# A change to a kernel

A Trainium2 kernel in raw Bass. Each change is traced through the code before it is run; then its result is given, and at the end why.

## The inputs

From the reference program:

~~~python
kernel_name = 'mk_conv_seq_d1_conv_nhwc256_r4_7c1208'
~~~

The reference program's inputs, by name, type and shape:

~~~text
x: float32 [32, 56, 56, 64]
L0_conv_norm1_w: float32 [64]
L0_conv_norm1_b: float32 [64]
L0_conv_qkv_w: float32 [192, 64]
L0_conv_proj_w: float32 [64, 64]
L0_conv_proj_b: float32 [64]
L0_conv_cpb_w1: float32 [128, 2]
L0_conv_cpb_b1: float32 [128]
L0_conv_cpb_w2: float32 [8, 128]
L0_conv_h_times: float32 []
L0_conv_pow_para: float32 []
L0_conv_ws_scalar: float32 []
L0_conv_ws_scalar2: float32 []
L0_conv_norm2_w: float32 [64]
L0_conv_norm2_b: float32 [64]
L0_conv_fc1_w: float32 [256, 64]
L0_conv_fc1_b: float32 [256]
L0_conv_fc2_w: float32 [64, 256]
L0_conv_fc2_b: float32 [64]
~~~

## The kernel

This version passes the check below. Parts that the changes do not touch are left out, as marked.

~~~python
from contextlib import ExitStack
import numpy as np
import concourse.bass as bass
from concourse import mybir
F32 = mybir.dt.float32
F16 = mybir.dt.float16
ACT = mybir.ActivationFunctionType
ALU = mybir.AluOpType
AX_X = mybir.AxisListType.X
WIN = 7
N = WIN * WIN
SHIFT = 3
HEADS = 8
D = 8
C = HEADS * D
HID = 4 * C
PAIRS = 4
W0 = 64
R = W0 + N
RM = R + 8
T = PAIRS * 2 * N
UP = 2 * PAIRS
UT = 2 * T
HT = UT // 2
HK = HEADS * N
TABLE = (2 * WIN - 1) ** 2
TCH = (TABLE + 1) // 2
DATA = 4 * D
VC = 2 * D + 2
EPS = 1e-5
U = 8
RING = 4
LAG = 4
FIRST = 7
def swin_block(nc, x, norm1_w, norm1_b, wqk_T, wv_T, proj_wT, proj_b, cpb_w1T, cpb_b1, cpb_w2T, h_times,
               pow_para, ws_scalar, ws_scalar2, norm2_w, norm2_b, fc1_wT, fc1_b, fc2_wT, fc2_b,
               c_ident, c_onehot, c_keys, c_lopart, c_diag, c_shift, c_grid, out):
    NSB = x.shape[0]
    ctx = ExitStack()
    with ctx:
        def sb(name, shape, dt=F32):
            return ctx.enter_context(nc.sbuf_tensor(name, shape, dt))
        def ps(name, shape):
            return ctx.enter_context(nc.psum_tensor(name, shape, F32))
        def sem(name):
            return ctx.enter_context(nc.semaphore(name))
        ident = sb("ident", [128, 128])
        onehot = sb("onehot", [TCH, 2, N, 128])
        grid = sb("grid", [2, TABLE])
        keys = sb("keys", [128, N], F16)
        lopart = sb("lopart", [128, 1])
        diag = sb("diag", [RM, 2 * 4, N], F16)
        shiftw = sb("shiftw", [RM, 4, 3, N], F16)
        n1w, n1b, n2w, n2b, fc2b = (sb(name, [2 * C, 1]) for name in ("n1w", "n1b", "n2w", "n2b", "fc2b"))
        projb = sb("projb", [R, C])
        wqk = sb("wqk", [2 * C, 2 * C])
        wv = sb("wv", [2 * C, 2, 4 * D])
        wproj = sb("wproj", [2 * C, C])
        w1 = sb("w1", [2 * C, HID])
        w2 = sb("w2", [128, 2, C])
        b1 = sb("b1", [128, 2])
        cpbw1 = sb("cpbw1", [2, 128])
        cpbb1 = sb("cpbb1", [128, 1])
        cpbw2 = sb("cpbw2", [128, HEADS])
        scal = sb("scal", [2, 4])
        st = sb("st", [2, 12, 4])
        tab = sb("tab", [2, 6, TABLE])
        hidden = sb("hidden", [128, 2 * TCH])
        tbs = sb("tbs", [TCH, 2, HEADS])
        mhalf = sb("mhalf", [R, UP])
        bias_t = sb("bias_t", [128, HEADS, N])
        bias_hi = sb("bias_hi", [128, HEADS, N], F16)
        bias_rows = sb("bias_rows", [128, HEADS, N], F16)
# ... lines 74 to 84 left out
        qp = [[sb(f"qp{n}{b}", [128, HEADS, T], F16) for b in range(2)] for n in range(2)]
        kp = [[sb(f"kp{n}{b}", [128, HEADS, T], F16) for b in range(2)] for n in range(2)]
        vx = [sb(f"vx{r}", [R, 16, 4, VC]) for r in range(RING)]
        nm = [sb(f"nm{n}", [RM, 2 * 4], F16) for n in range(LAG)]
        nmd = [sb(f"nmd{n}", [RM, 2 * 4, N], F16) for n in range(LAG)]
        pT = [sb(f"pT{n}", [R, 2, 4, N]) for n in range(LAG)]
        rec = sb("rec", [R, 4 * PAIRS, 2])
        on = sb("on", [R, UP, C])
# ... lines 93 to 104 left out
        parts = nc.dram_tensor("parts", [RING, 2, 2, 2, D, HEADS, T], F16, kind="Internal").ap()
        S = ps("S", [128, 512])
        ST = ps("ST", [128, 2, 512])
        O = ps("O", [128, 512])
        M = ps("M", [128, 4, 512])
        c_in = sem("c_in")
        c_zero = sem("c_zero")
        c_chain = sem("c_chain")
        c_ready = sem("c_ready")
        c_act = sem("c_act")
        c_pool = sem("c_pool")
        c_pe = sem("c_pe")
# ... lines 117 to 162 left out
        N_IN = 31
        ZEROED = 11
        C_ABS, C_POW, C_TAB, C_HID, C_TBS = 3, 13, 18, 19, 22
        def on_chip(u):
            return not isinstance(u, int) or 0 <= u < NSB
        def later(u, k=1):
            return not isinstance(u, int) or u >= k
        def rounds(eng, body):
            for i in range(-3, FIRST):
                body(i, i % 4)
            last = FIRST + 4 * ((NSB - 3 - FIRST) // 4)
            with eng.Fori(FIRST, last - 3, 4) as i:
                for t in range(4):
                    body(i + t, (FIRST + t) % 4)
            for i in range(last, NSB + 4):
                body(i, i % 4)
        def at_unit(i, k, back):
            return i + (k - back) // U, (k - back) % U
        def loaded(u, r):
            return 8 * u + 32 - 8 * (r % RING)
        block = ctx.enter_context(nc.Block())
        @block.sync
        def _(sp):
            ins = [(ident[:], c_ident), (onehot[:, 0], c_onehot[0]), (onehot[:, 1], c_onehot[1]),
                   (keys[:], c_keys), (lopart[:], c_lopart), (diag[:], c_diag), (shiftw[:], c_shift), (grid[:], c_grid),
                   (n1w[:], norm1_w), (n1b[:], norm1_b), (n2w[:], norm2_w), (n2b[:], norm2_b),
                   (projb[:], proj_b), (fc2b[:], fc2_b), (w2[:], fc2_wT), (b1[:], fc1_b), (cpbw1[:], cpb_w1T),
                   (cpbb1[:], cpb_b1), (cpbw2[:], cpb_w2T), (scal[:, 0:1], h_times), (scal[:, 1:2], ws_scalar),
                   (scal[:, 2:3], ws_scalar2), (scal[:, 3:4], pow_para)]
            for h in range(2):
                rows = slice(C * h, C * h + C)
                ins += [(wqk[rows], wqk_T), (wproj[rows], proj_wT), (w1[rows], fc1_wT), (wv[rows], wv_T)]
            for dst, src in ins:
                sp.dma_start(dst, src).then_inc(c_in, 16)
            sp.wait_ge(c_zero, ZEROED)
            sp.wait_ge(c_ready, 1)
            def held(value):
                return value if isinstance(value, int) else sp.snap(value)
            def load(u, r):
                src, used = [x[u, w] for w in range(2)], held(u - RING + 1)
                if later(u, RING):
                    sp.wait_ge(s_xres, used)
                for w in range(2):
                    sp.dma_start(xin[r % RING][W0 * w:W0 * w + N], src[w]).then_inc(s_x[r % RING], 16)
            def store(u, r):
                dst, made = [out[u, w] for w in range(2)], held(u + 1)
                sp.wait_ge(s_res, made)
                for w in range(2):
                    sp.dma_start(dst[w], res[r % 2][W0 * w:W0 * w + N].rearrange("n (a c) -> n a c", c=C)
                                 ).then_inc(s_out[r % 2], 16)
            def write_parts(u, r):
                sp.wait_ge(s_lo, u + 1)
                for b in range(2):
                    for qk in range(2):
                        sp.dma_start(parts[r % RING, b, qk].rearrange("s d h t -> (d h) s t"),
                                     hl[C * qk:C * qk + C, :, b].rearrange("m s a t -> m s (a t)")).then_inc(s_parts[b], 16)
            def read_parts(u, r, b):
                if b == 0 and later(u, 2):
                    sp.wait_ge(s_sh, U * u - U)
                sp.wait_ge(s_parts[b], 32 * u + 32)
                q, k, landed = qp[r % 2][b], kp[r % 2][b], s_q[r % 2][b]
                both = [parts[r % RING, b, qk].rearrange("s d h t -> (s d) h t") for qk in range(2)]
                sp.dma_start(q[0:2 * D], both[0]).then_inc(landed, 16)
                sp.dma_start(k[0:2 * D], both[1]).then_inc(landed, 16)
                sp.dma_start(q[2 * D:4 * D], both[0]).then_inc(landed, 16)
                sp.dma_start(k[2 * D:3 * D], parts[r % RING, b, 1, 1]).then_inc(landed, 16)
                sp.dma_start(k[3 * D:4 * D], parts[r % RING, b, 1, 0]).then_inc(landed, 16)
            def body(i, m):
                a, n, g = i + 1, i + 3, i - 4
                if on_chip(n):
                    load(n, m + 3)
                if on_chip(g):
                    store(g, m)
                if on_chip(a):
                    write_parts(a, m + 1)
                    read_parts(a, m + 1, 0)
                    read_parts(a, m + 1, 1)
            rounds(sp, body)
            for r in range(2):
                sp.wait_ge(s_out[r], 16 * NSB)
        @block.gpsimd
        def _(pool):
            for r in range(RING):
                nc.gpsimd.memset(xin[r][:], 0.0).then_inc(c_zero, 1)
            for r in range(LAG):
                nc.gpsimd.memset(nmd[r][:], 0.0).then_inc(c_zero, 1)
            nc.gpsimd.memset(mT[:], 0.0).then_inc(c_zero, 1)
            nc.gpsimd.memset(on[:], 0.0).then_inc(c_zero, 1)
            nc.gpsimd.memset(mhalf[:], -0.5).then_inc(c_zero, 1)
            pool.wait_ge(c_zero, ZEROED)
            pool.wait_ge(c_in, 16 * N_IN)
            pool.wait_ge(c_chain, C_POW)
            nc.gpsimd.tensor_tensor(tab[:, 4, :], tab[:, 3, :], tab[:, 5, :], ALU.pow).then_inc(c_pool, 1)
            def shift_rows(u, j):
                g = U * u + j
                pool.wait_ge(s_nm, g + 1)
                if later(u) or j >= LAG:
                    pool.wait_ge(s_sh, g + 1 - LAG)
# ... lines 261 to 284 left out
            def ln2_rows(u):
# ... lines 286 to 288 left out
                nc.gpsimd.tensor_tensor(z1[:], z0[:], rstd2[:].unsqueeze(2).broadcast_to([R, UP, C]),
                                        ALU.mult).then_inc(s_z1, 1)
            def body(i, m):
                f, n, d = i + 2, i + 3, i - 2
                for k in range(U):
                    if k == 0 and on_chip(i):
                        keep_residual(i, m)
                    if on_chip(i):
                        shift_rows(i, k)
                    if k == 1 and on_chip(f):
                        ln1_rows(f)
                    if k == 4 and on_chip(d):
                        ln2_rstd(d)
                        ln2_rows(d)
                    if k == 7 and on_chip(n):
                        ln1_rstd(n)
            rounds(pool, body)
        @block.scalar
        def _(act):
            act.wait_ge(c_chain, C_ABS)
            nc.scalar.activation(st[:, 2, 0:3], st[:, 1, 0:3], ACT.Exp, scale=-1.0).then_inc(c_act, 1)
            nc.scalar.activation(st[:, 3, 0:1], scal[:, 3:4], ACT.Exp, scale=-1.0).then_inc(c_act, 1)
            act.wait_ge(c_act, 2)
            nc.scalar.activation(st[:, 4, 0:3], st[:, 2, 0:3], ACT.Ln, bias=1.0).then_inc(c_act, 1)
            act.wait_ge(c_ready, 1)
            def square1(u):
                act.wait_ge(s_y0, u + 1)
                if later(u):
                    act.wait_ge(s_ss1, u)
                nc.scalar.activation(sq1[:], y0[:], ACT.Square).then_inc(s_sq1, 1)
            def high_parts(u):
# ... lines 320 to 323 left out
                nc.scalar.activation(hl[:, 0].rearrange("m b a t -> m a b t"),
                                     M[:, 0:2, 0:HT].rearrange("m a (b t) -> m a b t", b=2), ACT.Copy).then_inc(s_hi, 1)
            def place_v(u, r):
                act.wait_ge(s_vp, u + 1)
                dst = vx[r % RING][:].rearrange("n s h f -> n (s h) f")
                for e in range(2):
# ... lines 330 to 356 left out
            def evac_m(u):
# ... lines 358 to 360 left out
                nc.scalar.activation(mT[:, :, 0:N], M[:, 2, 0:HT].rearrange("c (w n) -> c w n", n=N),
                                     ACT.Identity, bias=fc2b[:, 0:1]).then_inc(s_mT, 1)
            def body(i, m):
                a, n, c, d, e = i + 1, i + 3, i - 1, i - 2, i - 3
                for k in range(U):
                    if k == 0 and on_chip(a):
                        high_parts(a)
                    if k == 1 and on_chip(a):
                        place_v(a, m + 1)
                    u, j = at_unit(i, k, 2)
                    if on_chip(u):
                        exp(u, j)
                    if k == 0 and on_chip(d):
                        square2(d)
                    if k == 2 and on_chip(e):
                        gelu(e, 0)
                        gelu(e, 1)
                    if k == 3 and on_chip(n):
                        square1(n)
                    if k == 4 and on_chip(c):
                        evac_oT(c)
                    if k == 5 and on_chip(e):
                        evac_m(e)
            rounds(act, body)
        @block.vector
        def _(dve):
            steps = [0]
            def then(ins):
                steps[0] += 1
                ins.then_inc(c_chain, 1)
                dve.wait_ge(c_chain, steps[0])
            V = nc.vector
            dve.wait_ge(c_in, 16 * N_IN)
            then(V.tensor_scalar(st[:, 0, 0:3], scal[:, 0:3], -1.0, None, ALU.mult))
            then(V.tensor_tensor(st[:, 1, 0:3], scal[:, 0:3], st[:, 0, 0:3], ALU.max))
            then(V.tensor_scalar(st[:, 5, 0:3], scal[:, 0:3], 0.0, None, ALU.max))
            dve.wait_ge(c_act, 3)
            then(V.tensor_tensor(st[:, 6, 0:3], st[:, 5, 0:3], st[:, 4, 0:3], ALU.add))
            then(V.tensor_scalar(st[:, 7, 0:1], st[:, 3, 0:1], 1.0, None, ALU.add))
            then(V.reciprocal(st[:, 8, 0:1], st[:, 7, 0:1]))
            then(V.reciprocal(st[:, 9, 0:1], st[:, 6, 2:3]))
            then(V.tensor_scalar(tab[:, 0, :], grid[:], st[:, 6, 0:1], None, ALU.mult))
            then(V.tensor_scalar(tab[:, 1, :], tab[:, 0, :], -1.0, None, ALU.mult))
            then(V.tensor_tensor(tab[:, 2, :], tab[:, 0, :], tab[:, 1, :], ALU.max))
            then(V.tensor_scalar(tab[:, 3, :], tab[:, 2, :], st[:, 6, 1:2], 1e-6, ALU.mult, ALU.add))
            then(V.tensor_scalar(tab[:, 1, :], tab[:, 0, :], 0.0, None, ALU.mult))
            then(V.tensor_scalar(tab[:, 5, :], tab[:, 1, :], st[:, 8, 0:1], None, ALU.add))
            then(V.tensor_scalar(tab[:, 1, :], tab[:, 0, :], 0.0, None, ALU.is_lt))
            then(V.tensor_scalar(tab[:, 2, :], tab[:, 0, :], 0.0, None, ALU.is_gt))
            then(V.tensor_tensor(tab[:, 0, :], tab[:, 2, :], tab[:, 1, :], ALU.subtract))
            dve.wait_ge(c_pool, 1)
            then(V.tensor_tensor(tab[:, 2, :], tab[:, 0, :], tab[:, 4, :], ALU.mult))
            then(V.tensor_scalar(tab[:, 1, :], tab[:, 2, :], st[:, 9, 0:1], None, ALU.mult))
            dve.wait_ge(c_pe, 1)
            then(V.tensor_scalar(hidden[:, 0:TABLE], M[:, 0, 0:TABLE], cpbb1[:, 0:1], 0.0, ALU.add, ALU.max))
            dve.wait_ge(c_pe, 3)
            then(V.memset(tbs[:], 0.0))
            then(V.tensor_copy(tbs[:, 0, :], M[0:TCH, 1, 0:HEADS]))
            then(V.tensor_copy(tbs[0:TABLE - TCH, 1, :], M[0:TABLE - TCH, 1, 8:8 + HEADS]))
            dve.wait_ge(c_pe, 4)
            flat = "p h q -> p (h q)"
            then(V.tensor_copy(bias_t[:].rearrange(flat), S[:, 0:HK]))
            then(V.tensor_copy(bias_hi[:], bias_t[:]))
            then(V.scalar_tensor_tensor(bias_rows[:], bias_hi[:], lopart[:, 0:1], bias_t[:], ALU.mult, ALU.add))
            for n in range(2):
                for b in range(2):
                    for h in range(HEADS):
                        then(V.tensor_copy(qp[n][b][:, h, :].rearrange("p (w q) -> p w q", q=N),
                                           bias_rows[:, h, :].unsqueeze(1).broadcast_to([128, 8, N])))
                    then(V.tensor_copy(kp[n][b][:].rearrange("p h (w k) -> p (h w) k", k=N),
                                       keys[:].unsqueeze(1).broadcast_to([128, 64, N])))
            then(V.tensor_scalar(wqk[:, 0:C], wqk[:, 0:C], float(D) ** -0.5, None, ALU.mult))
            for r in range(RING):
                then(V.memset(vx[r][:], 0.0))
                then(V.memset(vx[r][0:N, :, :, 2 * D:2 * D + 1], 1.0))
                then(V.memset(vx[r][W0:W0 + N, :, :, 2 * D + 1:2 * D + 2], 1.0))
            then(V.memset(S[:], -1.0))
            then(V.memset(ST[:], 0.0))
            dve.wait_ge(c_zero, ZEROED)
            V.memset(O[:], 1.0).then_inc(c_ready, 1)
            dve.wait_ge(c_ready, 1)
            def ln1_sum(u, r):
                dve.wait_ge(s_x[r % RING], loaded(u, r))
                V.tensor_reduce(sum1[:], xin[r % RING][:], AX_X, ALU.add).then_inc(s_sum1, 1)
            def ln1_center(u, r):
                dve.wait_ge(s_sum1, u + 1)
# ... lines 447 to 515 left out
            def result(u, r):
# ... lines 517 to 519 left out
                V.tensor_tensor(res[r % 2][:], M[0:R, 3, :], xres[r % RING][:].rearrange("r p c -> r (p c)"),
                                ALU.add).then_inc(s_res, 1)
            def body(i, m):
                a, f, n, c, d, e, g = i + 1, i + 2, i + 3, i - 1, i - 2, i - 3, i - 4
                for k in range(U):
# ... lines 525 to 557 left out
        def _(pe):
            MM = nc.tensor.matmul
            pe.wait_ge(c_in, 16 * N_IN)
            pe.wait_ge(c_chain, C_TAB)
            MM(M[:, 0, 0:TABLE], cpbw1[:], tab[:, 1, :], start=True, stop=True).then_inc(c_pe, 1)
            pe.wait_ge(c_chain, C_HID)
            for ch in range(2):
                rows = min(TCH, TABLE - ch * TCH)
                MM(M[0:rows, 1, 8 * ch:8 * ch + HEADS], hidden[:, ch * TCH:ch * TCH + rows], cpbw2[:],
                   start=True, stop=True).then_inc(c_pe, 1)
            pe.wait_ge(c_chain, C_TBS)
            for q in range(N):
                for ch in range(2):
                    mm = MM(S[:, 0:HK].rearrange("k (h n) -> k h n", n=N)[:, :, q], onehot[:, ch, q, :], tbs[:, ch, :],
                            start=(ch == 0), stop=(ch == 1))
            mm.then_inc(c_pe, 1)
            pe.wait_ge(c_ready, 1)
            def span(j):
                return T // 2 * (j % 2) + 2 * N * ((j % 4) // 2)
            def variant(r, j):
                return 2 * (r % 4 == 3 and j >= 4) + (j % 4 == 3)
            def scores(u, r, j):
# ... lines 580 to 584 left out
                q, key, v = qp[r % 2][b], kp[r % 2][b], variant(r, j)
# ... lines 586 to 708 left out
            def turn_back(u):
                pe.wait_ge(s_mT, u + 1)
                src = mT[:].rearrange("c w n -> c (w n)")
                for q in range(4):
                    mm = nc.tensor.transpose(M[0:R, 3, 2 * C * q:2 * C * q + 2 * C], src[:, 2 * W0 * q:2 * W0 * q + R],
                                             ident[:])
                mm.then_inc(s_mo, 1)
            def body(i, m):
                a, f, c, d, e, g = i + 1, i + 2, i - 1, i - 2, i - 3, i - 4
                for k in range(U):
# ... lines 719 to 754 left out
def shape_constants():
    ident = np.eye(128, dtype=np.float32)
    co = np.stack(np.meshgrid(np.arange(WIN), np.arange(WIN), indexing="ij")).reshape(2, -1)
    rel = co[:, :, None] - co[:, None, :]
    idx = (rel[0] + WIN - 1) * (2 * WIN - 1) + rel[1] + WIN - 1
    onehot = np.zeros((2 * TCH, N, 128), np.float32)
    keys = np.zeros((128, N), np.float16)
    lopart = np.zeros((128, 1), np.float32)
    lopart[DATA + N - 1:] = -1.0
    for first in (DATA, DATA + N - 1):
        for k in range(1, N):
            keys[first + k - 1, k] = 1.0
            for q in range(N):
                onehot[idx[q, k], q, first + k - 1] = 1.0
                onehot[idx[q, 0], q, first + k - 1] = -1.0
    onehot = np.ascontiguousarray(onehot.reshape(2, TCH, N, 128))
    part = np.where(np.arange(WIN) < WIN - SHIFT, 0, 1)
    prow, pcol = part[co[0]], part[co[1]]
    diag = np.zeros((RM, 2, 4, N), np.float16)
    shiftw = np.zeros((RM, 4, 3, N), np.float16)
# ... lines 775 to 787 left out
    line = (np.arange(-(WIN - 1), WIN, dtype=np.float32) / np.float32(WIN - 1)).astype(np.float32)
    grid = np.stack(np.meshgrid(line, line, indexing="ij")).reshape(2, -1).astype(np.float32)
    return ident, onehot, keys, lopart, diag.reshape(RM, 8, N), shiftw, np.ascontiguousarray(grid)
def kernel(x, L0_conv_norm1_w, L0_conv_norm1_b, L0_conv_qkv_w, L0_conv_proj_w, L0_conv_proj_b, L0_conv_cpb_w1,
# ... lines 792 to 795 left out
    B, H, W, _ = x.shape
    nh, nw = H // WIN, W // WIN
    def rows(a):
        return np.broadcast_to(np.asarray(a).reshape(1, -1), (R, np.asarray(a).size))
    xs = np.roll(np.asarray(x), (-SHIFT, -SHIFT), axis=(1, 2))
    xs = xs.reshape(B, nh, WIN, PAIRS, 2, WIN, C).transpose(0, 1, 4, 2, 5, 3, 6).reshape(B * nh // 2, 2, 2, N, PAIRS, C)
    xs = xs.transpose(0, 2, 3, 1, 4, 5).reshape(B * nh // 2, 2, N, UP, C)
    ident, onehot, keys, lopart, diag, shiftw, grid = shape_constants()
    twice = lambda a: np.tile(np.asarray(a).reshape(C, 1), (2, 1))
    two = lambda a: np.broadcast_to(np.asarray(a).reshape(1, 1), (2, 1))
    fc2_wT = np.asarray(L0_conv_fc2_w).T.reshape(2, 128, C).transpose(1, 0, 2)
    qkv = np.asarray(L0_conv_qkv_w).reshape(3, HEADS, D, C)
    ins = {
        "x": xs, "norm1_w": twice(L0_conv_norm1_w), "norm1_b": twice(L0_conv_norm1_b),
        "wqk_T": qkv[0:2].transpose(3, 0, 2, 1).reshape(C, 2 * C),
        "wv_T": qkv[2].reshape(4, 2, D, C).transpose(3, 1, 0, 2).reshape(C, 2, 4 * D),
        "proj_wT": np.asarray(L0_conv_proj_w).T, "proj_b": rows(L0_conv_proj_b),
        "cpb_w1T": np.asarray(L0_conv_cpb_w1).T, "cpb_b1": np.asarray(L0_conv_cpb_b1).reshape(-1, 1),
        "cpb_w2T": np.asarray(L0_conv_cpb_w2).T, "h_times": two(L0_conv_h_times), "pow_para": two(L0_conv_pow_para),
        "ws_scalar": two(L0_conv_ws_scalar), "ws_scalar2": two(L0_conv_ws_scalar2),
        "norm2_w": twice(L0_conv_norm2_w), "norm2_b": twice(L0_conv_norm2_b), "fc1_wT": np.asarray(L0_conv_fc1_w).T,
        "fc1_b": np.asarray(L0_conv_fc1_b).reshape(2, 128).T, "fc2_wT": fc2_wT, "fc2_b": twice(L0_conv_fc2_b),
        "c_ident": ident, "c_onehot": onehot, "c_keys": keys, "c_lopart": lopart, "c_diag": diag, "c_shift": shiftw,
        "c_grid": grid,
# ... lines 820 to 822 left out
    for name, a in ins.items():
        a = np.ascontiguousarray(a)
        arrays["in_" + name] = a
        aps[name] = nc.dram_tensor("in_" + name, a.shape, mybir.dt.from_np(a.dtype), kind="ExternalInput").ap()
    out = nc.dram_tensor("out", xs.shape, F32, kind="ExternalOutput").ap()
    swin_block(nc, out=out, **aps)
# ... lines 829 to 832 left out
    return np.roll(got, (SHIFT, SHIFT), axis=(1, 2))
~~~

## The check

Each version is built for the chip and then run in the instruction-level simulator with its race detector on. The run must end, and the outputs must be finite and agree with the reference within bounds. A version can fail by a data race, a semaphore race, a deadlock, NaN or inf, wrong values, a read of memory that it has not written, or a refusal by the build. The simulator fills memory that was never written with NaN and refuses most reads of bytes that still belong to an earlier tile.

## Change 1, to the kernel above

~~~diff
--- before.py
+++ after.py
@@ -23,18 +23,19 @@
 UT = 2 * T
 HT = UT // 2
 HK = HEADS * N
-TABLE = (2 * WIN - 1) ** 2
-TCH = (TABLE + 1) // 2
-DATA = 4 * D
+SPAN = 2 * WIN - 1
+KEYS = N - 1
+BIAS = 2 * KEYS
+HALF = KEYS // 2
 VC = 2 * D + 2
 EPS = 1e-5
 U = 8
+NVEC = 23 + SPAN
+NWT = 768
 RING = 4
 LAG = 4
 FIRST = 7
-def swin_block(nc, x, norm1_w, norm1_b, wqk_T, wv_T, proj_wT, proj_b, cpb_w1T, cpb_b1, cpb_w2T, h_times,
-               pow_para, ws_scalar, ws_scalar2, norm2_w, norm2_b, fc1_wT, fc1_b, fc2_wT, fc2_b,
-               c_ident, c_onehot, c_keys, c_lopart, c_diag, c_shift, c_grid, out):
+def swin_block(nc, x, c_vec, c_weights, c_projb, c_keys, c_diag, c_shift, out):
     NSB = x.shape[0]
     ctx = ExitStack()
     with ctx:
@@ -44,33 +45,33 @@
             return ctx.enter_context(nc.psum_tensor(name, shape, F32))
         def sem(name):
             return ctx.enter_context(nc.semaphore(name))
-        ident = sb("ident", [128, 128])
-        onehot = sb("onehot", [TCH, 2, N, 128])
-        grid = sb("grid", [2, TABLE])
-        keys = sb("keys", [128, N], F16)
-        lopart = sb("lopart", [128, 1])
+        vec = sb("vec", [128, NVEC])
+        weights = sb("weights", [128, NWT])
         diag = sb("diag", [RM, 2 * 4, N], F16)
         shiftw = sb("shiftw", [RM, 4, 3, N], F16)
-        n1w, n1b, n2w, n2b, fc2b = (sb(name, [2 * C, 1]) for name in ("n1w", "n1b", "n2w", "n2b", "fc2b"))
         projb = sb("projb", [R, C])
-        wqk = sb("wqk", [2 * C, 2 * C])
-        wv = sb("wv", [2 * C, 2, 4 * D])
-        wproj = sb("wproj", [2 * C, C])
-        w1 = sb("w1", [2 * C, HID])
-        w2 = sb("w2", [128, 2, C])
-        b1 = sb("b1", [128, 2])
-        cpbw1 = sb("cpbw1", [2, 128])
-        cpbb1 = sb("cpbb1", [128, 1])
-        cpbw2 = sb("cpbw2", [128, HEADS])
-        scal = sb("scal", [2, 4])
-        st = sb("st", [2, 12, 4])
-        tab = sb("tab", [2, 6, TABLE])
-        hidden = sb("hidden", [128, 2 * TCH])
-        tbs = sb("tbs", [TCH, 2, HEADS])
+        n1w, n1b, n2w, n2b, fc2b, lopart, cpbb1 = (vec[:, n:n + 1] for n in range(7))
+        b1 = vec[:, 7:9]
+        cpbw1 = vec[:, 9:11]
+        cpbw2 = vec[:, 11:11 + HEADS]
+        scal = vec[:, 19:23]
+        line = vec[:, 23:23 + SPAN]
+        ident = weights[:, 0:128]
+        wqk = weights[:, 128:256]
+        wproj = weights[:, 256:320]
+        w1 = weights[:, 320:576]
+        wv = weights[:, 576:640].rearrange("c (e f) -> c e f", e=2)
+        w2 = weights[:, 640:768].rearrange("k (a c) -> k a c", a=2)
+        st = sb("st", [128, 12, 4])
+        tab = sb("tab", [128, 8, SPAN])
+        sides = sb("sides", [128, 2, SPAN])
+        hidden = sb("hidden", [128, SPAN, SPAN])
+        first = sb("first", [W0 + HEADS, N])
+        heads = sb("heads", [W0 + HEADS, HALF, N])
         mhalf = sb("mhalf", [R, UP])
-        bias_t = sb("bias_t", [128, HEADS, N])
-        bias_hi = sb("bias_hi", [128, HEADS, N], F16)
-        bias_rows = sb("bias_rows", [128, HEADS, N], F16)
+        bias_t = sb("bias_t", [BIAS, HEADS, N])
+        bias_hi = sb("bias_hi", [BIAS, HEADS, N], F16)
+        bias_rows = sb("bias_rows", [BIAS, HEADS, N], F16)
         xin = [sb(f"xin{r}", [R, UP, C]) for r in range(RING)]
         xres = [sb(f"xres{r}", [R, UP, C]) for r in range(RING)]
         sum1 = sb("sum1", [R, UP])
@@ -103,17 +104,28 @@
         mT = sb("mT", [2 * C, UP, W0])
         res = [sb(f"res{r}", [R, UP * C]) for r in range(2)]
         parts = nc.dram_tensor("parts", [RING, 2, 2, 2, D, HEADS, T], F16, kind="Internal").ap()
+        spread = nc.dram_tensor("spread", [HEADS, KEYS, N], F32, kind="Internal").ap()
         S = ps("S", [128, 512])
         ST = ps("ST", [128, 2, 512])
         O = ps("O", [128, 512])
         M = ps("M", [128, 4, 512])
-        c_in = sem("c_in")
+        c_vec_in = sem("c_vec_in")
+        c_weights_in = sem("c_weights_in")
+        c_const_in = sem("c_const_in")
+        c_keys_in = [[sem(f"c_keys_in{n}{b}") for b in range(2)] for n in range(2)]
         c_zero = sem("c_zero")
+        c_blank = sem("c_blank")
+        c_values = sem("c_values")
         c_chain = sem("c_chain")
-        c_ready = sem("c_ready")
+        c_scaled = sem("c_scaled")
         c_act = sem("c_act")
         c_pool = sem("c_pool")
-        c_pe = sem("c_pe")
+        c_tb = sem("c_tb")
+        c_heads = sem("c_heads")
+        c_spread = sem("c_spread")
+        c_rows_in = sem("c_rows_in")
+        c_bias = sem("c_bias")
+        c_q = [[sem(f"c_q{n}{b}") for b in range(2)] for n in range(2)]
         s_x = [sem(f"s_x{r}") for r in range(RING)]
         s_sum1 = sem("s_sum1")
         s_y0 = sem("s_y0")
@@ -160,9 +172,10 @@
         s_mo = sem("s_mo")
         s_res = sem("s_res")
         s_out = [sem(f"s_out{r}") for r in range(2)]
-        N_IN = 31
-        ZEROED = 11
-        C_ABS, C_POW, C_TAB, C_HID, C_TBS = 3, 13, 18, 19, 22
+        ZEROED = RING + 2
+        BLANK = 3
+        VALUES = 3 * RING
+        C_EXP, C_BASE, C_HID = 2, 10, 19
         def on_chip(u):
             return not isinstance(u, int) or 0 <= u < NSB
         def later(u, k=1):
@@ -183,25 +196,15 @@
         block = ctx.enter_context(nc.Block())
         @block.sync
         def _(sp):
-            ins = [(ident[:], c_ident), (onehot[:, 0], c_onehot[0]), (onehot[:, 1], c_onehot[1]),
-                   (keys[:], c_keys), (lopart[:], c_lopart), (diag[:], c_diag), (shiftw[:], c_shift), (grid[:], c_grid),
-                   (n1w[:], norm1_w), (n1b[:], norm1_b), (n2w[:], norm2_w), (n2b[:], norm2_b),
-                   (projb[:], proj_b), (fc2b[:], fc2_b), (w2[:], fc2_wT), (b1[:], fc1_b), (cpbw1[:], cpb_w1T),
-                   (cpbb1[:], cpb_b1), (cpbw2[:], cpb_w2T), (scal[:, 0:1], h_times), (scal[:, 1:2], ws_scalar),
-                   (scal[:, 2:3], ws_scalar2), (scal[:, 3:4], pow_para)]
-            for h in range(2):
-                rows = slice(C * h, C * h + C)
-                ins += [(wqk[rows], wqk_T), (wproj[rows], proj_wT), (w1[rows], fc1_wT), (wv[rows], wv_T)]
-            for dst, src in ins:
-                sp.dma_start(dst, src).then_inc(c_in, 16)
-            sp.wait_ge(c_zero, ZEROED)
-            sp.wait_ge(c_ready, 1)
+            sp.dma_start(vec[:], c_vec).then_inc(c_vec_in, 16)
             def held(value):
                 return value if isinstance(value, int) else sp.snap(value)
             def load(u, r):
                 src, used = [x[u, w] for w in range(2)], held(u - RING + 1)
                 if later(u, RING):
                     sp.wait_ge(s_xres, used)
+                else:
+                    sp.wait_ge(c_zero, u + 1)
                 for w in range(2):
                     sp.dma_start(xin[r % RING][W0 * w:W0 * w + N], src[w]).then_inc(s_x[r % RING], 16)
             def store(u, r):
@@ -216,27 +219,52 @@
                     for qk in range(2):
                         sp.dma_start(parts[r % RING, b, qk].rearrange("s d h t -> (d h) s t"),
                                      hl[C * qk:C * qk + C, :, b].rearrange("m s a t -> m s (a t)")).then_inc(s_parts[b], 16)
+            def load_weights():
+                sp.dma_start(weights[:], c_weights).then_inc(c_weights_in, 16)
+            def load_constants():
+                for dst, src in ((diag, c_diag), (shiftw, c_shift), (projb, c_projb)):
+                    sp.dma_start(dst[:], src).then_inc(c_const_in, 16)
+            def load_keys(n):
+                for b in range(2):
+                    sp.dma_start(kp[n][b][0:BIAS], c_keys).then_inc(c_keys_in[n][b], 16)
+            def spread_bias():
+                sp.wait_ge(c_heads, 3)
+                for half in range(2):
+                    sp.dma_start(spread[:, HALF * half:HALF * half + HALF], heads[W0 * half:W0 * half + HEADS]
+                                 ).then_inc(c_spread, 16)
+                sp.wait_ge(c_spread, 32)
+                for half in range(2):
+                    sp.dma_start(bias_t[KEYS * half:KEYS * half + KEYS], spread.rearrange("h k q -> k h q")
+                                 ).then_inc(c_rows_in, 16)
             def read_parts(u, r, b):
                 if b == 0 and later(u, 2):
                     sp.wait_ge(s_sh, U * u - U)
                 sp.wait_ge(s_parts[b], 32 * u + 32)
                 q, k, landed = qp[r % 2][b], kp[r % 2][b], s_q[r % 2][b]
                 both = [parts[r % RING, b, qk].rearrange("s d h t -> (s d) h t") for qk in range(2)]
-                sp.dma_start(q[0:2 * D], both[0]).then_inc(landed, 16)
-                sp.dma_start(k[0:2 * D], both[1]).then_inc(landed, 16)
-                sp.dma_start(q[2 * D:4 * D], both[0]).then_inc(landed, 16)
-                sp.dma_start(k[2 * D:3 * D], parts[r % RING, b, 1, 1]).then_inc(landed, 16)
-                sp.dma_start(k[3 * D:4 * D], parts[r % RING, b, 1, 0]).then_inc(landed, 16)
+                sp.dma_start(q[BIAS:BIAS + 2 * D], both[0]).then_inc(landed, 16)
+                sp.dma_start(k[BIAS:BIAS + 2 * D], both[1]).then_inc(landed, 16)
+                sp.dma_start(q[BIAS + 2 * D:BIAS + 4 * D], both[0]).then_inc(landed, 16)
+                sp.dma_start(k[BIAS + 2 * D:BIAS + 3 * D], parts[r % RING, b, 1, 1]).then_inc(landed, 16)
+                sp.dma_start(k[BIAS + 3 * D:BIAS + 4 * D], parts[r % RING, b, 1, 0]).then_inc(landed, 16)
             def body(i, m):
                 a, n, g = i + 1, i + 3, i - 4
                 if on_chip(n):
                     load(n, m + 3)
+                if isinstance(i, int) and i == -3:
+                    load_weights()
+                if isinstance(i, int) and i == -2:
+                    load_constants()
+                    load_keys(0)
+                    spread_bias()
                 if on_chip(g):
                     store(g, m)
                 if on_chip(a):
                     write_parts(a, m + 1)
                     read_parts(a, m + 1, 0)
                     read_parts(a, m + 1, 1)
+                if isinstance(i, int) and i == -1:
+                    load_keys(1)
             rounds(sp, body)
             for r in range(2):
                 sp.wait_ge(s_out[r], 16 * NSB)
@@ -244,15 +272,21 @@
         def _(pool):
             for r in range(RING):
                 nc.gpsimd.memset(xin[r][:], 0.0).then_inc(c_zero, 1)
-            for r in range(LAG):
-                nc.gpsimd.memset(nmd[r][:], 0.0).then_inc(c_zero, 1)
+            nc.gpsimd.memset(mhalf[:], -0.5).then_inc(c_zero, 1)
             nc.gpsimd.memset(mT[:], 0.0).then_inc(c_zero, 1)
-            nc.gpsimd.memset(on[:], 0.0).then_inc(c_zero, 1)
-            nc.gpsimd.memset(mhalf[:], -0.5).then_inc(c_zero, 1)
+            def power_of_distance():
+                pool.wait_ge(c_chain, C_BASE)
+                nc.gpsimd.tensor_tensor(tab[:, 3, :], tab[:, 2, :], tab[:, 7, :], ALU.pow).then_inc(c_pool, 1)
+            def blank_values(r):
+                nc.gpsimd.memset(vx[r][:], 0.0).then_inc(c_values, 1)
+                pool.wait_ge(c_values, 3 * r + 1)
+                nc.gpsimd.memset(vx[r][0:N, :, :, 2 * D:2 * D + 1], 1.0).then_inc(c_values, 1)
+                nc.gpsimd.memset(vx[r][W0:W0 + N, :, :, 2 * D + 1:2 * D + 2], 1.0).then_inc(c_values, 1)
+                pool.wait_ge(c_values, 3 * r + 3)
             pool.wait_ge(c_zero, ZEROED)
-            pool.wait_ge(c_in, 16 * N_IN)
-            pool.wait_ge(c_chain, C_POW)
-            nc.gpsimd.tensor_tensor(tab[:, 4, :], tab[:, 3, :], tab[:, 5, :], ALU.pow).then_inc(c_pool, 1)
+            blank_values(0)
+            blank_values(1)
+            power_of_distance()
             def shift_rows(u, j):
                 g = U * u + j
                 pool.wait_ge(s_nm, g + 1)
@@ -290,6 +324,10 @@
                                         ALU.mult).then_inc(s_z1, 1)
             def body(i, m):
                 f, n, d = i + 2, i + 3, i - 2
+                if isinstance(i, int) and i == 0:
+                    blank_values(2)
+                    blank_values(3)
+                    pool.wait_ge(c_const_in, 48)
                 for k in range(U):
                     if k == 0 and on_chip(i):
                         keep_residual(i, m)
@@ -305,12 +343,15 @@
             rounds(pool, body)
         @block.scalar
         def _(act):
-            act.wait_ge(c_chain, C_ABS)
-            nc.scalar.activation(st[:, 2, 0:3], st[:, 1, 0:3], ACT.Exp, scale=-1.0).then_inc(c_act, 1)
-            nc.scalar.activation(st[:, 3, 0:1], scal[:, 3:4], ACT.Exp, scale=-1.0).then_inc(c_act, 1)
-            act.wait_ge(c_act, 2)
-            nc.scalar.activation(st[:, 4, 0:3], st[:, 2, 0:3], ACT.Ln, bias=1.0).then_inc(c_act, 1)
-            act.wait_ge(c_ready, 1)
+            act.wait_ge(c_vec_in, 16)
+            act.wait_ge(c_chain, C_EXP)
+            nc.scalar.activation(st[:, 1, :], st[:, 0, :], ACT.Exp, scale=-1.0).then_inc(c_act, 1)
+            act.wait_ge(c_act, 1)
+            nc.scalar.activation(st[:, 2, 0:3], st[:, 1, 0:3], ACT.Ln, bias=1.0).then_inc(c_act, 1)
+            def place_bias(n, b):
+                act.wait_ge(c_bias, 1)
+                nc.scalar.activation(qp[n][b][0:BIAS].rearrange("p h (w q) -> p h w q", q=N),
+                                     bias_rows[:].unsqueeze(2).broadcast_to([BIAS, HEADS, 8, N]), ACT.Copy).then_inc(c_q[n][b], 1)
             def square1(u):
                 act.wait_ge(s_y0, u + 1)
                 if later(u):
@@ -325,6 +366,8 @@
                                      M[:, 0:2, 0:HT].rearrange("m a (b t) -> m a b t", b=2), ACT.Copy).then_inc(s_hi, 1)
             def place_v(u, r):
                 act.wait_ge(s_vp, u + 1)
+                if not later(u, RING):
+                    act.wait_ge(c_values, 3 * u + 3)
                 dst = vx[r % RING][:].rearrange("n s h f -> n (s h) f")
                 for e in range(2):
                     rows = slice(W0 * e, W0 * e + N)
@@ -362,7 +405,12 @@
                                      ACT.Identity, bias=fc2b[:, 0:1]).then_inc(s_mT, 1)
             def body(i, m):
                 a, n, c, d, e = i + 1, i + 3, i - 1, i - 2, i - 3
+                if isinstance(i, int) and i == 0:
+                    place_bias(0, 1)
+                    act.wait_ge(c_zero, ZEROED)
                 for k in range(U):
+                    if isinstance(i, int) and i == 0 and k in (5, 7):
+                        place_bias(1, k // 7)
                     if k == 0 and on_chip(a):
                         high_parts(a)
                     if k == 1 and on_chip(a):
@@ -390,55 +438,50 @@
                 ins.then_inc(c_chain, 1)
                 dve.wait_ge(c_chain, steps[0])
             V = nc.vector
-            dve.wait_ge(c_in, 16 * N_IN)
-            then(V.tensor_scalar(st[:, 0, 0:3], scal[:, 0:3], -1.0, None, ALU.mult))
-            then(V.tensor_tensor(st[:, 1, 0:3], scal[:, 0:3], st[:, 0, 0:3], ALU.max))
-            then(V.tensor_scalar(st[:, 5, 0:3], scal[:, 0:3], 0.0, None, ALU.max))
-            dve.wait_ge(c_act, 3)
-            then(V.tensor_tensor(st[:, 6, 0:3], st[:, 5, 0:3], st[:, 4, 0:3], ALU.add))
-            then(V.tensor_scalar(st[:, 7, 0:1], st[:, 3, 0:1], 1.0, None, ALU.add))
-            then(V.reciprocal(st[:, 8, 0:1], st[:, 7, 0:1]))
-            then(V.reciprocal(st[:, 9, 0:1], st[:, 6, 2:3]))
-            then(V.tensor_scalar(tab[:, 0, :], grid[:], st[:, 6, 0:1], None, ALU.mult))
-            then(V.tensor_scalar(tab[:, 1, :], tab[:, 0, :], -1.0, None, ALU.mult))
-            then(V.tensor_tensor(tab[:, 2, :], tab[:, 0, :], tab[:, 1, :], ALU.max))
-            then(V.tensor_scalar(tab[:, 3, :], tab[:, 2, :], st[:, 6, 1:2], 1e-6, ALU.mult, ALU.add))
-            then(V.tensor_scalar(tab[:, 1, :], tab[:, 0, :], 0.0, None, ALU.mult))
-            then(V.tensor_scalar(tab[:, 5, :], tab[:, 1, :], st[:, 8, 0:1], None, ALU.add))
-            then(V.tensor_scalar(tab[:, 1, :], tab[:, 0, :], 0.0, None, ALU.is_lt))
-            then(V.tensor_scalar(tab[:, 2, :], tab[:, 0, :], 0.0, None, ALU.is_gt))
-            then(V.tensor_tensor(tab[:, 0, :], tab[:, 2, :], tab[:, 1, :], ALU.subtract))
+            V.memset(S[:], -1.0).then_inc(c_blank, 1)
+            V.memset(ST[:], 0.0).then_inc(c_blank, 1)
+            V.memset(O[:], 1.0).then_inc(c_blank, 1)
+            dve.wait_ge(c_vec_in, 16)
+            then(V.scalar_tensor_tensor(st[:, 0, 0:3], scal[:, 0:3], -1.0, scal[:, 0:3], ALU.mult, ALU.max))
+            then(V.tensor_scalar(st[:, 0, 3:4], scal[:, 3:4], 1.0, None, ALU.mult))
+            then(V.tensor_scalar(st[:, 3, 0:3], scal[:, 0:3], 0.0, None, ALU.max))
+            dve.wait_ge(c_act, 1)
+            then(V.tensor_scalar(st[:, 4, 0:1], st[:, 1, 3:4], 1.0, None, ALU.add))
+            then(V.reciprocal(st[:, 5, 0:1], st[:, 4, 0:1]))
+            then(V.tensor_scalar(tab[:, 7, :], line, 0.0, st[:, 5, 0:1], ALU.mult, ALU.add))
+            dve.wait_ge(c_act, 2)
+            then(V.tensor_tensor(st[:, 6, 0:3], st[:, 3, 0:3], st[:, 2, 0:3], ALU.add))
+            then(V.tensor_scalar(tab[:, 0, :], line, st[:, 6, 0:1], None, ALU.mult))
+            then(V.scalar_tensor_tensor(tab[:, 1, :], tab[:, 0, :], -1.0, tab[:, 0, :], ALU.mult, ALU.max))
+            then(V.tensor_scalar(tab[:, 2, :], tab[:, 1, :], st[:, 6, 1:2], 1e-6, ALU.mult, ALU.add))
+            then(V.reciprocal(st[:, 7, 0:1], st[:, 6, 2:3]))
+            then(V.tensor_scalar(tab[:, 4, :], tab[:, 0, :], 0.0, None, ALU.is_lt))
+            then(V.tensor_scalar(tab[:, 5, :], tab[:, 0, :], 0.0, None, ALU.is_gt))
+            then(V.tensor_tensor(tab[:, 6, :], tab[:, 5, :], tab[:, 4, :], ALU.subtract))
             dve.wait_ge(c_pool, 1)
-            then(V.tensor_tensor(tab[:, 2, :], tab[:, 0, :], tab[:, 4, :], ALU.mult))
-            then(V.tensor_scalar(tab[:, 1, :], tab[:, 2, :], st[:, 9, 0:1], None, ALU.mult))
-            dve.wait_ge(c_pe, 1)
-            then(V.tensor_scalar(hidden[:, 0:TABLE], M[:, 0, 0:TABLE], cpbb1[:, 0:1], 0.0, ALU.add, ALU.max))
-            dve.wait_ge(c_pe, 3)
-            then(V.memset(tbs[:], 0.0))
-            then(V.tensor_copy(tbs[:, 0, :], M[0:TCH, 1, 0:HEADS]))
-            then(V.tensor_copy(tbs[0:TABLE - TCH, 1, :], M[0:TABLE - TCH, 1, 8:8 + HEADS]))
-            dve.wait_ge(c_pe, 4)
-            flat = "p h q -> p (h q)"
-            then(V.tensor_copy(bias_t[:].rearrange(flat), S[:, 0:HK]))
-            then(V.tensor_copy(bias_hi[:], bias_t[:]))
-            then(V.scalar_tensor_tensor(bias_rows[:], bias_hi[:], lopart[:, 0:1], bias_t[:], ALU.mult, ALU.add))
-            for n in range(2):
-                for b in range(2):
-                    for h in range(HEADS):
-                        then(V.tensor_copy(qp[n][b][:, h, :].rearrange("p (w q) -> p w q", q=N),
-                                           bias_rows[:, h, :].unsqueeze(1).broadcast_to([128, 8, N])))
-                    then(V.tensor_copy(kp[n][b][:].rearrange("p h (w k) -> p (h w) k", k=N),
-                                       keys[:].unsqueeze(1).broadcast_to([128, 64, N])))
-            then(V.tensor_scalar(wqk[:, 0:C], wqk[:, 0:C], float(D) ** -0.5, None, ALU.mult))
-            for r in range(RING):
-                then(V.memset(vx[r][:], 0.0))
-                then(V.memset(vx[r][0:N, :, :, 2 * D:2 * D + 1], 1.0))
-                then(V.memset(vx[r][W0:W0 + N, :, :, 2 * D + 1:2 * D + 2], 1.0))
-            then(V.memset(S[:], -1.0))
-            then(V.memset(ST[:], 0.0))
-            dve.wait_ge(c_zero, ZEROED)
-            V.memset(O[:], 1.0).then_inc(c_ready, 1)
-            dve.wait_ge(c_ready, 1)
+            then(V.scalar_tensor_tensor(tab[:, 1, :], tab[:, 3, :], st[:, 7, 0:1], tab[:, 6, :], ALU.mult, ALU.mult))
+            then(V.tensor_scalar(sides[:, 0, :], tab[:, 1, :], cpbw1[:, 0:1], None, ALU.mult))
+            then(V.tensor_scalar(sides[:, 1, :], tab[:, 1, :], cpbw1[:, 1:2], cpbb1, ALU.mult, ALU.add))
+            then(V.tensor_tensor(hidden[:], sides[:, 0, :].unsqueeze(2).broadcast_to([128, SPAN, SPAN]),
+                                 sides[:, 1, :].unsqueeze(1).broadcast_to([128, SPAN, SPAN]), ALU.add))
+            then(V.tensor_scalar(hidden[:], hidden[:], 0.0, None, ALU.max))
+            dve.wait_ge(c_weights_in, 16)
+            V.tensor_scalar(wqk[:, 0:C], wqk[:, 0:C], float(D) ** -0.5, None, ALU.mult).then_inc(c_scaled, 1)
+            def gather_heads():
+                dve.wait_ge(c_tb, 1)
+                then(V.tensor_copy(first[:], S[0:W0 + HEADS, 0:N]))
+                for src, lo, hi in ((S[0:W0 + HEADS, N:10 * N], 0, 9), (ST[0:W0 + HEADS, 0, 0:10 * N], 9, 19),
+                                    (ST[0:W0 + HEADS, 1, 0:5 * N], 19, 24)):
+                    part = V.tensor_tensor(heads[:, lo:hi, :], src.rearrange("h (k q) -> h k q", q=N),
+                                           first[:].unsqueeze(1).broadcast_to([W0 + HEADS, hi - lo, N]), ALU.subtract)
+                    part.then_inc(c_heads, 1)
+            def place_bias(n, b):
+                dve.wait_ge(c_rows_in, 32)
+                then(V.tensor_copy(bias_hi[:], bias_t[:]))
+                V.scalar_tensor_tensor(bias_rows[:], bias_hi[:], lopart[0:BIAS], bias_t[:], ALU.mult, ALU.add).then_inc(c_bias, 1)
+                dve.wait_ge(c_bias, 1)
+                V.tensor_copy(qp[n][b][0:BIAS].rearrange("p h (w q) -> p h w q", q=N),
+                              bias_rows[:].unsqueeze(2).broadcast_to([BIAS, HEADS, 8, N])).then_inc(c_q[n][b], 1)
             def ln1_sum(u, r):
                 dve.wait_ge(s_x[r % RING], loaded(u, r))
                 V.tensor_reduce(sum1[:], xin[r % RING][:], AX_X, ALU.add).then_inc(s_sum1, 1)
@@ -521,6 +564,10 @@
                                 ALU.add).then_inc(s_res, 1)
             def body(i, m):
                 a, f, n, c, d, e, g = i + 1, i + 2, i + 3, i - 1, i - 2, i - 3, i - 4
+                if isinstance(i, int) and i == -2:
+                    gather_heads()
+                if isinstance(i, int) and i == 0:
+                    place_bias(0, 0)
                 for k in range(U):
                     if k == 0:
                         if on_chip(d):
@@ -557,21 +604,16 @@
         @block.tensor
         def _(pe):
             MM = nc.tensor.matmul
-            pe.wait_ge(c_in, 16 * N_IN)
-            pe.wait_ge(c_chain, C_TAB)
-            MM(M[:, 0, 0:TABLE], cpbw1[:], tab[:, 1, :], start=True, stop=True).then_inc(c_pe, 1)
+            pe.wait_ge(c_vec_in, 16)
+            pe.wait_ge(c_blank, BLANK)
             pe.wait_ge(c_chain, C_HID)
-            for ch in range(2):
-                rows = min(TCH, TABLE - ch * TCH)
-                MM(M[0:rows, 1, 8 * ch:8 * ch + HEADS], hidden[:, ch * TCH:ch * TCH + rows], cpbw2[:],
-                   start=True, stop=True).then_inc(c_pe, 1)
-            pe.wait_ge(c_chain, C_TBS)
-            for q in range(N):
-                for ch in range(2):
-                    mm = MM(S[:, 0:HK].rearrange("k (h n) -> k h n", n=N)[:, :, q], onehot[:, ch, q, :], tbs[:, ch, :],
-                            start=(ch == 0), stop=(ch == 1))
-            mm.then_inc(c_pe, 1)
-            pe.wait_ge(c_ready, 1)
+            for n in range(HALF + 1):
+                for half in range(2):
+                    kr, kc = divmod(HALF * half + n if n else 0, WIN)
+                    dst = S[:] if n < 10 else ST[:, n // 10 - 1, :]
+                    mm = MM(dst[W0 * half:W0 * half + HEADS, N * (n % 10):N * (n % 10) + N], cpbw2,
+                            hidden[:, kr:kr + WIN, kc:kc + WIN], start=True, stop=True, tile_position=(0, W0 * half))
+            mm.then_inc(c_tb, 1)
             def span(j):
                 return T // 2 * (j % 2) + 2 * N * ((j % 4) // 2)
             def variant(r, j):
@@ -582,6 +624,9 @@
                     pe.wait_ge(s_nm, U * u + j)
                 if j % 4 == 0:
                     pe.wait_ge(s_q[r % 2][b], 80 * (u // 2) + 80)
+                    if not later(u, 2):
+                        pe.wait_ge(c_q[u % 2][b], 1)
+                        pe.wait_ge(c_keys_in[u % 2][b], 16)
                 q, key, v = qp[r % 2][b], kp[r % 2][b], variant(r, j)
                 for w in range(2):
                     t = slice(span(j) + N * w, span(j) + N * w + N)
@@ -715,6 +760,11 @@
                 mm.then_inc(s_mo, 1)
             def body(i, m):
                 a, f, c, d, e, g = i + 1, i + 2, i - 1, i - 2, i - 3, i - 4
+                if i == -2:
+                    pe.wait_ge(c_weights_in, 16)
+                    pe.wait_ge(c_scaled, 1)
+                if i == 0:
+                    pe.wait_ge(c_const_in, 48)
                 for k in range(U):
                     u2, j2 = at_unit(i, k, 2)
                     r2 = m if k >= 2 else m + 3
@@ -755,19 +805,11 @@
 def shape_constants():
     ident = np.eye(128, dtype=np.float32)
     co = np.stack(np.meshgrid(np.arange(WIN), np.arange(WIN), indexing="ij")).reshape(2, -1)
-    rel = co[:, :, None] - co[:, None, :]
-    idx = (rel[0] + WIN - 1) * (2 * WIN - 1) + rel[1] + WIN - 1
-    onehot = np.zeros((2 * TCH, N, 128), np.float32)
-    keys = np.zeros((128, N), np.float16)
+    keys = np.zeros((BIAS, HEADS, 8, N), np.float16)
     lopart = np.zeros((128, 1), np.float32)
-    lopart[DATA + N - 1:] = -1.0
-    for first in (DATA, DATA + N - 1):
-        for k in range(1, N):
-            keys[first + k - 1, k] = 1.0
-            for q in range(N):
-                onehot[idx[q, k], q, first + k - 1] = 1.0
-                onehot[idx[q, 0], q, first + k - 1] = -1.0
-    onehot = np.ascontiguousarray(onehot.reshape(2, TCH, N, 128))
+    lopart[KEYS:BIAS] = -1.0
+    for row in range(BIAS):
+        keys[row, :, :, N - 2 - row % KEYS] = 1.0
     part = np.where(np.arange(WIN) < WIN - SHIFT, 0, 1)
     prow, pcol = part[co[0]], part[co[1]]
     diag = np.zeros((RM, 2, 4, N), np.float16)
@@ -786,8 +828,7 @@
                         unseen = ((prow != r) & bool(v // 2)) | ((pcol != c) & bool(v % 2 and w == 1))
                         shiftw[first + row, v, :] = np.where(unseen, factor, 0.0)
     line = (np.arange(-(WIN - 1), WIN, dtype=np.float32) / np.float32(WIN - 1)).astype(np.float32)
-    grid = np.stack(np.meshgrid(line, line, indexing="ij")).reshape(2, -1).astype(np.float32)
-    return ident, onehot, keys, lopart, diag.reshape(RM, 8, N), shiftw, np.ascontiguousarray(grid)
+    return ident, keys.reshape(BIAS, HEADS, 8 * N), lopart, diag.reshape(RM, 8, N), shiftw, line
 def kernel(x, L0_conv_norm1_w, L0_conv_norm1_b, L0_conv_qkv_w, L0_conv_proj_w, L0_conv_proj_b, L0_conv_cpb_w1,
            L0_conv_cpb_b1, L0_conv_cpb_w2, L0_conv_h_times, L0_conv_pow_para, L0_conv_ws_scalar, L0_conv_ws_scalar2,
            L0_conv_norm2_w, L0_conv_norm2_b, L0_conv_fc1_w, L0_conv_fc1_b, L0_conv_fc2_w, L0_conv_fc2_b):
@@ -800,23 +841,24 @@
     xs = np.roll(np.asarray(x), (-SHIFT, -SHIFT), axis=(1, 2))
     xs = xs.reshape(B, nh, WIN, PAIRS, 2, WIN, C).transpose(0, 1, 4, 2, 5, 3, 6).reshape(B * nh // 2, 2, 2, N, PAIRS, C)
     xs = xs.transpose(0, 2, 3, 1, 4, 5).reshape(B * nh // 2, 2, N, UP, C)
-    ident, onehot, keys, lopart, diag, shiftw, grid = shape_constants()
-    twice = lambda a: np.tile(np.asarray(a).reshape(C, 1), (2, 1))
-    two = lambda a: np.broadcast_to(np.asarray(a).reshape(1, 1), (2, 1))
+    ident, keys, lopart, diag, shiftw, line = shape_constants()
+    def twice(a):
+        a = np.asarray(a)
+        return np.tile(a.reshape(C, a.size // C), (2, 1))
+    def every(*a):
+        return np.broadcast_to(np.concatenate([np.asarray(v).reshape(-1) for v in a]), (128, sum(np.asarray(v).size for v in a)))
+    qkv = np.asarray(L0_conv_qkv_w).reshape(3, HEADS, D, C)
     fc2_wT = np.asarray(L0_conv_fc2_w).T.reshape(2, 128, C).transpose(1, 0, 2)
-    qkv = np.asarray(L0_conv_qkv_w).reshape(3, HEADS, D, C)
+    vectors = [twice(L0_conv_norm1_w), twice(L0_conv_norm1_b), twice(L0_conv_norm2_w), twice(L0_conv_norm2_b),
+               twice(L0_conv_fc2_b), lopart, np.asarray(L0_conv_cpb_b1).reshape(128, 1),
+               np.asarray(L0_conv_fc1_b).reshape(2, 128).T, np.asarray(L0_conv_cpb_w1), np.asarray(L0_conv_cpb_w2).T,
+               every(L0_conv_h_times, L0_conv_ws_scalar, L0_conv_ws_scalar2, L0_conv_pow_para), every(line)]
+    matrices = [ident, twice(qkv[0:2].transpose(3, 0, 2, 1)), twice(np.asarray(L0_conv_proj_w).T),
+                twice(np.asarray(L0_conv_fc1_w).T), twice(qkv[2].reshape(4, 2, D, C).transpose(3, 1, 0, 2)),
+                fc2_wT.reshape(128, 2 * C)]
     ins = {
-        "x": xs, "norm1_w": twice(L0_conv_norm1_w), "norm1_b": twice(L0_conv_norm1_b),
-        "wqk_T": qkv[0:2].transpose(3, 0, 2, 1).reshape(C, 2 * C),
-        "wv_T": qkv[2].reshape(4, 2, D, C).transpose(3, 1, 0, 2).reshape(C, 2, 4 * D),
-        "proj_wT": np.asarray(L0_conv_proj_w).T, "proj_b": rows(L0_conv_proj_b),
-        "cpb_w1T": np.asarray(L0_conv_cpb_w1).T, "cpb_b1": np.asarray(L0_conv_cpb_b1).reshape(-1, 1),
-        "cpb_w2T": np.asarray(L0_conv_cpb_w2).T, "h_times": two(L0_conv_h_times), "pow_para": two(L0_conv_pow_para),
-        "ws_scalar": two(L0_conv_ws_scalar), "ws_scalar2": two(L0_conv_ws_scalar2),
-        "norm2_w": twice(L0_conv_norm2_w), "norm2_b": twice(L0_conv_norm2_b), "fc1_wT": np.asarray(L0_conv_fc1_w).T,
-        "fc1_b": np.asarray(L0_conv_fc1_b).reshape(2, 128).T, "fc2_wT": fc2_wT, "fc2_b": twice(L0_conv_fc2_b),
-        "c_ident": ident, "c_onehot": onehot, "c_keys": keys, "c_lopart": lopart, "c_diag": diag, "c_shift": shiftw,
-        "c_grid": grid,
+        "x": xs, "c_vec": np.concatenate(vectors, axis=1), "c_weights": np.concatenate(matrices, axis=1),
+        "c_projb": rows(L0_conv_proj_b), "c_keys": keys, "c_diag": diag, "c_shift": shiftw,
     }
     nc = bacc.Bacc("TRN2", target_bir_lowering=False, num_devices=1)
     arrays, aps = {}, {}
~~~

### Trace

1. The hunks in order.
- Constants: KEYS=48, BIAS=96, HALF=24, SPAN=13, NVEC=36, NWT=768; TABLE, TCH and DATA go.
- SBUF: `vec` and `weights` replace many small tiles, which become views; `tab`, `st`, `hidden` have new shapes and `sides`, `first`, `heads` are new; `bias_*` has 96 rows; `onehot` goes.
- DRAM `spread` is added. `c_in`, `c_ready`, `c_pe` give way to 13 new names, 19 semaphores in all, since `c_keys_in` and `c_q` hold four each.
- SP: loads are spread over bodies -3, -2, -1; `spread_bias` is added; q/k data moves to rows 96..127.
- Pool: memsets of `nmd` and `on` go; `vx` blanking and the power are there.
- ACT: two setup activations, `place_bias`, a `c_values` wait.
- DVE: PSUM memsets come first, then a 19-step chain, `gather_heads`, `place_bias`.
- PE: 50 matmuls into S and ST, new waits.
- Host: packed inputs, reversed key order.

2. Packing. The vectors are 5+1+1+2+2+8+4+13=36 columns: `lopart` 5, `cpbb1` 6, `b1` 7:9, `cpbw1` 9:11, `cpbw2` 11:19, `scal` 19:23, `line` 23:36. The views match. `every(...)` lists h_times, ws_scalar, ws_scalar2, pow_para, the old scal order. The weights are 128+128+64+256+64+128=768 with the same transposes, and `twice` stacks both 64-row halves. This agrees with NWT.

3. Does the chain count match? st0 (1), st0[3] (2 = C_EXP), st3 (3), st4 (4), st5 (5), tab7 (6), st6 (7), tab0 (8), tab1 (9), tab2 (10 = C_BASE), st7, tab4, tab5, tab6 (14), tab1 (15), sides (16, 17), hidden (18, 19 = C_HID). The Pool power reads tab2 and tab7, both complete by 10. DVE writes tab4..6 meanwhile, which are other bytes, and overwrites nothing that Pool reads. `c_act` reaches 1 for Exp and 2 for Ln, and each consumer waits for its value. Exp reads all four columns of st0, all written.

4. Mathematics. Softplus is max(x,0)+ln(1+exp(-|x|)); the exponent is 1/(1+exp(-pow)). `hidden[a,b]` is relu(w0·t[a]+w1·t[b]+b), with the first grid axis on `unsqueeze(2)`. For a key (kr,kc) the table index is q-k+6, so a window starting at (r,c) stands for key (6-r,6-c), i.e. key 48-n. n=0 is key 48, the subtracted one. Row 0 is n=1, key 47; `N - 2 - row % KEYS` gives 47. Row 47 gives 0. A per-query constant cancels in the softmax, so changing the reference key from 0 to 48 is harmless.

5. PSUM placement. n=0..9 go to S columns 0..489, n=10..19 to ST bank 0, n=20..24 to ST bank 1 columns 0..244. Rows are 0..7 and 64..71 with tile positions (0,0) and (0,64), consistent with output start partitions. Each matmul is start and stop alone, so bit clearing in the shared bank (the Trainium skill's PSUM page: bits are cleared, not data) loses nothing. Gather ranges 0:9, 9:19, 19:24 fit 9, 10 and 5 blocks. Rows 8..63 of S and ST hold the memsets, and PE waits `c_blank >= 3`, so no NaN enters `heads`.

6. The old code memset S to -1 after the bias work; now it comes before. Does bias data stay in gap rows 49..63 or 113..127? Matmuls write only 0..7 and 64..71, which belong to window rows; the gap keeps -1. That scores covers the window rows is in left-out lines, but the old memset value there also had to be overwritten.

7. `spread`: halves [8,24,49] fill k 0..23 and 24..47, keys n=1..24 and 25..48. `c_spread >= 32` precedes both reads, the full count of both DMAs. The DMA page says an earlier DMA is ordered only by its semaphore; that wait supplies it. `c_rows_in >= 32` guards `bias_t`. hi in rows 0..47 and remainder in 48..95 match `lopart[KEYS:BIAS] = -1`.

8. May PE overwrite S before the gather ends? The first `scores` waits `c_q[0][0]`, incremented by DVE after both the gather and `c_rows_in`. `c_q[0][1]` follows `c_bias`, later than the gather too. Other PE uses of S or ST before then lie in left-out lines; the visible projections use M.

9. Key and query tiles. `kp` rows 0..95 come from `c_keys` [96,8,392], `qp` rows 0..95 from `place_bias`, data from 96: five DMAs of 16 make the 80 in `80 * (u // 2) + 80`. For u=0,1 PE waits `c_q` and `c_keys_in`, one DMA each. Row ranges are disjoint. Whether `scores` contracts all 128 rows is left out; it is not edited there.

10. Deadlock at the start? DVE body -2 waits `c_tb`, which needs only the finished chain. SP body -3 loads x0 and weights; body -2 loads x1, then waits `c_heads >= 3`, which DVE gives after body -3, fed by x0. At i=0 ACT waits `c_bias`, given by DVE before its k loop. `place_bias(1, 0)` at k=5 and (1,1) at k=7 precede unit 1's need. No cycle among printed lines.

11. Blanks. Load u<4 waits `c_zero >= u+1`, with `xin[u]` memset as number u+1. `vx`: place_v(0) waits 3, (1) waits 6, (2) 9, (3) 12; Pool blanks 2 and 3 at i=0, before ACT i=1 and i=2 use them. The second and third memsets wait for the full blank, as Pool cores need. ACT waits ZEROED=6 at i=0, before `evac_m(0)` at i=3.

12. Removed memsets of `nmd` and `on`. Are gap rows now NaN? `diag` has the full [RM,8,N] shape of `nmd`, and O is still memset to 1.0 on all rows, which fits full-row writes. The writers in `shift_rows` and `normalise` are left out, so this stays open and no fault follows.

13. Constants: `diag` and `projb` on Pool, `shiftw` and `diag` on PE, each behind `c_const_in >= 48` at i=0. Weights are behind `c_weights_in` and `c_scaled` at i=-2, before f=0. `if i == -2` on PE lacks the isinstance test; PE runs its bodies in a plain Python `range` loop, without Fori, so `i` is always an int there.

14. Weighing: counts, key order, blanks and orderings close. The riskiest new access is the reuse of S and ST for bias tables, closed by `pe.wait_ge(c_q[u % 2][b], 1)`. What remains is the unseen writers of `nmd` and `on`. The forecast is a pass.

Verdict before the run: it passes the check (chance of passing: 79 in 100).

### Result

The version passed the check. It also gave the right result on a Trainium2 chip.

## Why change 1 passed

A near version failed with a data race:

~~~text
RaceCondition: Serialization hazard (Pool instruction with Q7 core 0 writing SBUF partitions 64-79 then Pool instruction with Q7 core 4 writing SBUF partitions 64-79): the earlier instruction is Pool instruction #13 and engine Pool is only synchronized with Pool instructions through #11 when the current instruction issues; two Q7 cores both reading, or both writing, the same 16 SBUF partitions at the same time can corrupt data and hang the Pool engine (seen on trn2 hardware). Make the Pool engine wait for the earlier instruction's completion before it issues the current one.
Earlier instruction:
[cut]
~~~

From that version to this one:

~~~diff
--- before.py
+++ after.py
@@ -283,4 +283,5 @@
                 nc.gpsimd.memset(vx[r][0:N, :, :, 2 * D:2 * D + 1], 1.0).then_inc(c_values, 1)
                 nc.gpsimd.memset(vx[r][W0:W0 + N, :, :, 2 * D + 1:2 * D + 2], 1.0).then_inc(c_values, 1)
+                pool.wait_ge(c_values, 3 * r + 3)
             pool.wait_ge(c_zero, ZEROED)
             blank_values(0)
~~~

The easiest break is in `blank_values`. The last memset starts at partition W0 = 64 and covers 64..112. As the message shows with core 0 writing 64-79, Pool cores are counted from the operand's start, so its core 0 writes 64-79. A full `vx` memset starts at 0 and covers 113 rows, so its core 4 writes 64-79. `pool.wait_ge(c_values, 3 * r + 3)` makes Pool wait for all three memsets before anything later issues. Within one call, `pool.wait_ge(c_values, 3 * r + 1)` orders the blank before the two memsets of ones, whose partitions (0..48 and 64..112) share no group of 16.

The near version lacks only the closing wait. Its message has core 0 writing 64-79, then core 4 writing 64-79, with Pool synchronized only through #11 and the earlier instruction being #13. That fits #11 as a blank and #13 as the memset from W0. The later instruction is cut off; it is likely the next `memset(vx[r][:], 0.0)`, with r not pinned. The rule comes from the message. The Trainium skill's GPSIMD page supports the wait: consecutive Pool instructions are no barrier between the cores.

The trace in hindsight. The forecast was right, but its reasons only partly reach the main risk. Step 11 closed `vx` with "The second and third memsets wait for the full blank", which is true and covers `3 * r + 1`. It never tested the opposite order, the memset from 64 followed by a memset from 0, which `3 * r + 3` closes. Step 14 put the greatest risk on S and ST instead. No conclusion of a step is false; the phrase "one DMA each" in step 9 is wrong for `c_q`, which a DVE or ACT instruction raises, while `c_keys_in` counts one DMA. Steps 6, 8, 9, 12 and 13 lean on left-out lines. The pass settles for the simulator the doubts about gap rows of `nmd` and `on` and about early use of S or ST; the stated correct chip result supports the values there.

To carry over. When setup memsets move to Pool and some start at partition 64 while neighbours start at 0, map the cores from each start and check a completion wait in both directions, including after the last memset of each call.
